# A change to a kernel

A Trainium2 kernel in raw Bass. Each change is traced through the code before it is run; then its result is given, and at the end why.

## The inputs

From the reference program:

~~~python
kernel_name = 'mk_gnn_resnorm_d4_gnn_r16_9fa0d0'
~~~

The reference program's inputs, by name, type and shape:

~~~text
x: float32 [6250, 64]
src: int32 [206250]
dst: int32 [206250]
edge_attr_64: float32 [206250, 64]
L0_gnn_W: float32 [64, 64]
L0_gnn_b: float32 [64]
L0_gnn_gamma: float32 [64]
L0_gnn_beta: float32 [64]
L1_gnn_Kv2v: float32 [4, 64, 64]
L1_gnn_Ke2v: float32 [4, 64, 64]
L1_gnn_Vv2v: float32 [4, 64, 64]
L1_gnn_Ve2v: float32 [4, 64, 64]
L1_gnn_Wu: float32 [4, 128, 128]
L1_gnn_bu: float32 [4, 128]
L1_gnn_ln_g: float32 [4, 128]
L1_gnn_ln_b: float32 [4, 128]
L1_gnn_Wm: float32 [4, 128, 64]
L1_gnn_bm: float32 [4, 64]
L1_gnn_mln_g: float32 [4, 64]
L1_gnn_mln_b: float32 [4, 64]
L1_gnn_Wc: float32 [256, 64]
L1_gnn_bc: float32 [64]
L1_gnn_bn_g: float32 [64]
L1_gnn_bn_b: float32 [64]
L2_gnn_W: float32 [64, 64]
L2_gnn_b: float32 [64]
L3_gnn_beta: float32 [1]
~~~

## The kernel

This version passes the check below. Parts that the changes do not touch are left out, as marked.

~~~python
from contextlib import ExitStack
import concourse.bass as bass
from concourse import mybir
F32 = mybir.dt.float32
BF16 = mybir.dt.bfloat16
I32 = mybir.dt.int32
ALU = mybir.AluOpType
ACT = mybir.ActivationFunctionType
AX = mybir.AxisListType.X
DVE = mybir.EngineType.DVE
PE = mybir.EngineType.PE
P = 128
N = 6250
E = 206250
D = 64
H = 4
G = 4
U = 4
T = -(-E // (P * U * G)) * U * G
NG = T // G
NBK = NG // U
NC = -(-N // P)
NP = NC * P
WIN = P
NW = NP + G * WIN
RUN = 256
RUNS = T * P // RUN
EDGES = NC + 1
PART = 10
NB = 7
BC = NC // NB
ROW1 = D + H * D
PAIR = D + 2 * H * D
SUM3 = D + 1
EPS = 1e-5
EPS1 = 128 * EPS
EPS_NORM = 1e-12
NBLK = -(-NP // 512)
TC = [min(P, T - i) for i in range(0, T, P)]
S = 8
R = T // S
SU = 4
KEY = 13
DUP = 256.0
DD = 7
CH_N = 392
GRP = 4 * CH_N
HALF = 2 * GRP
SLOTS = 4
NU = -(-NC // 2)
W_N = 448
WIDE = 2 * W_N
NQ = NP // WIDE
ASLOTS = 4
XB = 4
BIG = 1.0e30
ARENA = 26112
MAGIC = float(0x5F3759DF)
assert NBK % 2 == 1 and NC == NB * BC and EDGES % PART == 0
assert T == S * R and R % SU == 2 and NP == 2 * HALF and NP == NQ * WIDE and N + S <= NP and N < 1 << KEY
def steps(eng, body, n, first, last=0, u=U, spare=0):
    for g in range(first):
        body(g, g // u, g % u, False)
    with eng.Fori(first // u, (n - spare) // u) as k:
        for s in range(u):
            body(u * k + s, k, s, True)
    for g in range(n - spare, n + last):
        body(g, g // u, g % u, False)
def after(eng, semaphore, value):
    if not isinstance(value, int) or value > 0:
        eng.wait_ge(semaphore, value)
def gnn(nc, a, out):
    ctx = ExitStack()
    with ctx:
        def sb(name, shape, dt=F32):
            return ctx.enter_context(nc.sbuf_tensor(name, shape, dt))
        def sem(name):
            return ctx.enter_context(nc.semaphore(name))
        def dram(name, shape, dt=F32):
            return nc.dram_tensor(name, shape, dt, kind="Internal").ap()
# ... lines 81 to 88 left out
        acc = sb("acc", [P, 2, NW])
# ... lines 90 to 143 left out
        def view(words, shape, parts=(0, P), dt=F32):
            at = arena[parts[0]:parts[1], top[0]:top[0] + words]
            top[0] += words
            at = at if dt == F32 else at.bitcast(dt)
            if len(shape) > 1:
                names = "abcde"[:len(shape)]
                at = at.rearrange(f"p ({' '.join(names)}) -> p {' '.join(names)}",
                                  **dict(zip(names, shape)))
            return at
# ... lines 153 to 189 left out
        both = arena[:, 0:NP]
# ... lines 191 to 194 left out
        nh_t = view(NP, [NP])
        shift_b = view(NP // 2, [NP // 2]).bitcast(BF16)
        nh_b = view(NU * P, [NU, P])
        far_w = [arena[:, top[0] + i * WIDE:top[0] + (i + 1) * WIDE].bitcast(BF16).rearrange(
            "p (a n) -> p a n", a=2) for i in range(2)]
        expo = [view(WIDE, [2, W_N]) for _ in range(XB)]
        den_e, den_o = view(WIDE, [WIDE]), view(WIDE, [WIDE])
        nh_two = arena[:, top[0] - 6 * WIDE:top[0] - 6 * WIDE + 2 * NC * D].rearrange("p (c a d) -> p c a d", a=2, d=D)
        top[0] = ARENA - ASLOTS * 2 * WIDE
        assert nh_two.shape[0] == P and 2 * NC * D <= ARENA - ASLOTS * 2 * WIDE - (NP + NP // 2 + NU * P)
        blk_a = [view(2 * WIDE, [2, WIDE]) for _ in range(ASLOTS)]
        top[0] = 2 * G * WIN
        pair = [view(G * PAIR, [G, PAIR]) for _ in range(U)]
# ... lines 208 to 223 left out
        psum = ctx.enter_context(nc.psum_tensor("psum", [P, 8, 512], F32))
# ... lines 225 to 257 left out
            def __init__(self, tag, slots):
                self.blk_in = [sem(f"blk_in{tag}_{i}") for i in range(slots)]
                self.used = sem(f"blk_used{tag}")
                self.sums = sem(f"half_sums{tag}")
                self.taken = sem(f"half_taken{tag}")
# ... lines 263 to 266 left out
        m_peak = sem("m_peak")
        x_in = [sem(f"adj_x_in{i}") for i in range(ASLOTS)]
        x_dots = sem("x_dots")
        x_exp = sem("x_exp")
        x_prob = sem("x_prob")
        x_used = sem("x_used")
        x_even = sem("x_den_even")
        x_odd = sem("x_den_odd")
        x_merged = sem("x_merged")
        x_sums = sem("x_sums")
        x_taken = sem("x_taken")
        idx_ready = sem("idx_ready1")
        dst_ready = sem("dst_ready1")
        kv_in = [sem(f"kv_in{s}") for s in range(U)]
# ... lines 281 to 292 left out
        chain1 = sem("chain1")
# ... lines 294 to 299 left out
        gm_ready = sem("gm_ready")
        o_done = sem("o_done")
        o_taken = sem("o_taken")
        chain2 = sem("chain2")
        sums1 = sem("sums1")
        added1 = sem("added1")
        y_affine = sem("y_affine")
        msg_ready = sem("msg_ready")
        CH = 15
        C2 = 1
        block = ctx.enter_context(nc.Block())
        loads = [
            (dst_t[:, :], a["dst_t"]),
# ... lines 313 to 322 left out
        ALL_IN = 16 * len(loads)
# ... lines 324 to 334 left out
        def bases(engine, tiles):
            _, regs = nc.values_load_multi_w_load_instructions(
                tiles, engines=(engine,), min_val=0, max_val=N,
                skip_runtime_bounds_check_because="destinations are nodes")
            return regs
        def stream_heads(engine):
            return [bases(engine, dst_t[0:1, j * R:j * R + 1])[0] for j in range(1, S)]
        key_runs = key_lin.rearrange("(j r e) -> r j e", j=S, r=R)
        def strided(t):
            return t.rearrange("p (j r) -> p j r", j=S)
        def sides(u):
            return range(min(2, NC - 2 * u))
        def rows_of(side):
            return slice(side * D, (side + 1) * D)
        def span(q, i):
            return slice(q * WIDE + i * W_N, q * WIDE + (i + 1) * W_N)
        def halves_of(half, i):
            return slice(half * HALF + i * CH_N, half * HALF + (i + 1) * CH_N)
        def group_bases(engine, g):
            first = dst_t[0:1, bass.ds(g * G, U * G)].rearrange("p (u t) -> p u t", t=G)[:, :, 0]
            return bases(engine, first)
        def block_offsets(engine, g):
            _, regs = nc.values_load_multi_w_load_instructions(
                offs[0:1, bass.ds(g * G, U * G)], engines=(engine,), min_val=0, max_val=(G - 1) * WIN,
                skip_runtime_bounds_check_because="every node has an edge, so a tile begins at most a window on")
            return regs
        @block.vector
        def _(dve):
            V = nc.vector
            def link(ins, mark=None):
                vcount[0] += 1
                ins.then_inc(dve_step, 1)
                dve.wait_ge(dve_step, vcount[0])
                if mark:
                    marks[mark] = vcount[0]
            def act_done(name):
                dve.wait_ge(act_step, act_number[name])
            def wide(v):
                return v.unsqueeze(2).to_broadcast([P, NC, D])
            def rows_norm(dst, src, spare, name):
                total, mean = small[:, 0:NC], dn[:, :]
                link(V.tensor_reduce(total, src, AX, ALU.add))
                link(V.tensor_scalar(mean, total, 1.0 / D, None, ALU.mult))
                link(V.tensor_tensor(src, src, wide(mean), ALU.subtract))
                link(V.tensor_tensor(spare, src, src, ALU.mult))
                link(V.tensor_reduce(total, spare, AX, ALU.add))
                link(V.tensor_scalar(total, total, 1.0 / D, EPS, ALU.mult, ALU.add), mark=name)
                act_done(name)
                link(V.reciprocal(mean, total))
                link(V.tensor_tensor(dst, src, wide(mean), ALU.mult), mark=name + "_out")
            def bn_vectors(name, gamma, beta, src):
                sizes = [(i, min(512, N - i)) for i in range(0, N, 512)]
                for j, (i, n) in enumerate(sizes):
                    link(V.bn_stats(bn_out[0:D, j, :], src[:, i:i + n]))
                mean, var = small[0:D, 50:51], small[0:D, 51:52]
                scale, shift_ = small[0:D, 54:55], small[0:D, 56:57]
                link(V.bn_aggr(small[0:D, 50:52], bn_out[0:D, 0:len(sizes), :].rearrange("p a b -> p (a b)")))
                link(V.tensor_scalar(var, var, EPS, None, ALU.add), mark=name)
                act_done(name)
                link(V.reciprocal(small[0:D, 53:54], var))
                link(V.tensor_tensor(scale, small[0:D, 53:54], gamma, ALU.mult))
                link(V.tensor_tensor(small[0:D, 55:56], scale, mean, ALU.mult))
                link(V.tensor_tensor(shift_, beta, small[0:D, 55:56], ALU.subtract), mark=name + "_vec")
                return scale, shift_
            def evict(name, *ops):
                for b in range(NB):
                    dve.wait_ge(pe_batch, pe_number[name, b])
                    for op in ops:
                        link(op(slice(b * BC, (b + 1) * BC), node_ps[b % 2]), mark=f"{name}{b}")
            def spaced(ps, n):
                return ps[:, 0:BC * P].rearrange("p (c d) -> p c d", c=BC)[:, :, 0:n]
            def one_hot(dst, g):
                return V.tensor_tensor(
                    dst, rel[:, bass.ds(g * G, G)].unsqueeze(2).to_broadcast([P, G, WIN]),
                    iota_f[:, :].unsqueeze(1).to_broadcast([P, G, WIN]), ALU.is_equal)
# ... lines 410 to 423 left out
            def count(values, n, c, counts):
                vcount[0] += 1
                V.tensor_scalar(below[c % PART][:, 0:n], values, node_f[:, c:c + 1], 0.0, ALU.is_le, ALU.add,
                                accum_out=counts[:, c:c + 1]).then_inc(dve_step, 1)
# ... lines 428 to 494 left out
            def hot(g, k, s):
                after(dve, hot_kept[s % 2], 16 * (2 * k + s // 2))
                one_hot(hot_out[s % 2], g).then_inc(hot_made, 1)
# ... lines 498 to 523 left out
            for z in range(2):
                dve.wait_ge(hot_kept[z], 16 * (NG // 2))
                dve.wait_ge(keys_kept[z], 16 * (NG // 2))
            def take_halves(d, to):
                for half in range(2):
                    for i in range(8):
                        dve.wait_ge(d.sums, 16 * half + 8 + i + 1)
                        link(V.tensor_copy(to[:, halves_of(half, i)], psum[:, i, 0:CH_N]))
                        dve.sem_inc(d.taken, 1)
            def add_heads(at_, mark):
                for j, head in enumerate(stream_heads(DVE)):
                    own = at_[:, bass.ds(head, 1)]
                    link(V.tensor_tensor(own, own, at_[:, N + 1 + j:N + 2 + j], ALU.add), mark=mark)
            take_halves(dense0, both)
            add_heads(both, "heads0")
            for half in range(2):
                dve.wait_ge(pe_batch, pe_number["fold0", half])
                own = acc[0:D, 0, half * HALF:(half + 1) * HALF].rearrange("p (i n) -> p i n", n=CH_N)
                link(V.tensor_tensor(own, own, psum[0:D, :, 0:CH_N], ALU.add), mark=f"fold0{half}")
# ... lines 543 to 563 left out
            Q = G * H
            def halves(p):
                return p.rearrange("p t (a n) -> p t a n", a=2)
            def product(k, s):
                z = s % 2
                dve.wait_ge(kv_in[s], 64 * (k + 1))
                dve.wait_ge(keys_in[s], 16 * (k + 1))
                dve.wait_ge(q_in[z], 64 * (2 * k + s // 2 + 1))
                V.tensor_tensor(halves(pair[s][:, :, D:PAIR]), halves(pair[s][:, :, D:PAIR]),
                                q[z].unsqueeze(2).to_broadcast([P, G, 2, H * D]), ALU.mult).then_inc(products, 1)
            held = []
            def sweep1(i, k, s, inside):
                now = [inside or 0 <= i - lag < NG for lag in range(5)]
                z, odd = s % 2, (s + 1) % 2
                if now[4] and s == 0:
                    held[:] = group_bases(DVE, i - 4)
                def stats(t):
                    for h in range(H):
                        V.bn_stats(st[:, t * H + h, :], halves(pair[s][:, :, D:PAIR])[:, t, :, h * D:(h + 1) * D]
                                   ).then_inc(stats1, 1)
                def gate_m(h):
                    dve.wait_ge(m_done, H * (i - 1) + h + 1)
                    dve.wait_ge(gated, H * (i - 1) + h + 1)
                    V.scalar_tensor_tensor(gm[odd][:, h, :, :].rearrange("p t n -> p (t n)"),
                                           psum[:, 4 + h % 2, :], cols[:, 0, h:h + 1],
                                           gate[:, h % 2, :], ALU.add, ALU.mult).then_inc(gm_ready, 1)
                def add():
                    dve.wait_ge(sums1, 2 * (i - 3))
                    after(dve, added1, i - 4)
                    own = acc[:, :, bass.ds(held[s], G * WIN)]
                    V.tensor_tensor(own, own, psum[:, 0:2, :], ALU.add).then_inc(added1, 1)
                if now[0]:
                    after(dve, chain1, i * CH)
                    dve.wait_ge(products, i + 1)
                    stats(0)
                    stats(1)
                if now[1]:
# ... lines 601 to 612 left out
                def small_step(ins):
                    ins.then_inc(chain1, 1)
                    n[0] += 1
                def settle():
                    dve.wait_ge(chain1, i * CH + n[0])
                if now[0]:
                    dve.wait_ge(stats1, Q * (i + 1))
# ... lines 620 to 654 left out
                    product(k + (s + 1) // U, (s + 1) % U)
                if now[3]:
                    V.tensor_tensor(y[odd], o_sb[odd], root[:, Q:2 * Q].unsqueeze(2).to_broadcast([P, Q, D]),
                                    ALU.mult).then_inc(chain2, 1)
                if now[1]:
                    gate_m(3)
                if now[4]:
                    add()
            product(0, 0)
            steps(dve, sweep1, NG, 8, 4, spare=U)
            dve.wait_ge(added1, NG)
            act_done(f"fm{NBLK - 1}")
            dve.wait_ge(xn_in, 16)
            scale, shift_ = bn_vectors("bn1", vecs[:, 4:5], vecs[:, 5:6], fm)
            link(V.tensor_scalar(fm, fm, scale, shift_, ALU.mult, ALU.add))
            link(V.scalar_tensor_tensor(fm, fm, 0.01, fm, ALU.mult, ALU.max), mark="y1_f")
            evict("y1_n", lambda c, ps: V.tensor_tensor(xa[:, c, :], spaced(ps, D), xn[:, c, :], ALU.add))
            link(V.tensor_tensor(xa, xa, xn, ALU.add))
# ... lines 673 to 707 left out
            for n in range(NU * NQ):
# ... lines 709 to 713 left out
                V.tensor_tensor(own, own, psum[:, 4 * b:4 * b + 4, 0:W_N].rearrange("p (i a) n -> p a i n", a=2)[:, 0:z],
                                ALU.max).then_inc(m_peak, 1)
            dve.wait_ge(m_peak, NU * NQ)
            link(V.tensor_tensor(peak, peak, acc[:, 1, 0:NP], ALU.max))
            for j, head in enumerate(heads):
# ... lines 719 to 734 left out
            def prob(n):
                m, i = n // 2, n % 2
                z = len(sides(m % NU))
                if i == 0:
                    dve.wait_ge(x_in[m % ASLOTS], 16 * (m // ASLOTS + 1))
                dve.wait_ge(x_exp, n + 1)
                own = expo[n % XB][:, 0:z, :]
                V.scalar_tensor_tensor(own, own, BIG, blk_a[m % ASLOTS][:, 0:z, i * W_N:(i + 1) * W_N],
                                       ALU.min, ALU.mult).then_inc(x_prob, 1)
            def sum_odd(n):
                m, i = n // 2, n % 2
                u, w = m % NU, m // NU
                if 2 * u + 1 == NC:
                    dve.wait_ge(x_odd, n)
                    dve.sem_inc(x_odd, 1)
                else:
                    dve.wait_ge(x_prob, n + 1)
                    own, new = den_o[:, i * W_N:(i + 1) * W_N], expo[n % XB][:, 1, :]
                    if u == 0:
                        after(dve, x_merged, w)
                        V.tensor_copy(own, new).then_inc(x_odd, 1)
                    else:
                        dve.wait_ge(x_odd, n - 1)
                        V.tensor_tensor(own, own, new, ALU.add).then_inc(x_odd, 1)
                if u == NU - 1 and i == 1:
                    dve.wait_ge(x_odd, n + 1)
                    dve.wait_ge(x_even, n + 1)
                    V.tensor_tensor(acc[:, 1, w * WIDE:(w + 1) * WIDE], den_e, den_o, ALU.add).then_inc(x_merged, 1)
            last = 2 * NU * NQ
            for n in range(last):
                prob(n)
                if n >= 1:
                    sum_odd(n - 1)
            sum_odd(last - 1)
            dve.wait_ge(x_taken, NQ)
            dve.wait_ge(x_merged, NQ)
            add_heads(acc[:, 1, 0:NP], "den3")
            add_heads(acc[:, 0, 0:NP], "heads3")
            for b in range(NB):
                dve.wait_ge(pe_batch, pe_number["y3_n", b])
# ... lines 775 to 783 left out
        def _(act):
            A = nc.scalar
            def dve_done(mark):
                act.wait_ge(dve_step, marks[mark])
            def root(mark, v):
                dve_done(mark)
                A.activation(v, v, ACT.Sqrt).then_inc(act_step, 1)
            root("deg", dn[:, :])
            dve_done("dinv")
            A.dma_start(dinv_flat.rearrange("(p c) -> p c", c=NC), dn[:, :]).then_inc(dinv_out, 16)
            act.wait_ge(dinv_out, 16)
            A.dma_start(dinv_cols, dinv_flat.rearrange("(o n) -> o n", o=1).to_broadcast([D, NP])).then_inc(dinv_in, 16)
            dve_done("bm_parts")
# ... lines 797 to 802 left out
            A.dma_start(key_lin[full:T * P].rearrange("(t e) -> t e", e=P), turned[0:TC[-1], T // P, :]).then_inc(lin_out, 16)
            act.wait_ge(lin_out, 32)
            for r in range(2):
                A.dma_start(key_rows[r], key_runs[r:r + 1].to_broadcast([P, S, P])).then_inc(rows_in[r], 16)
            def keys_out(g, k, s, inside):
                z = s % 2
                after(act, keys_kept[z], 16 * (2 * k + s // 2))
                for j in range(2):
                    act.wait_ge(keys0_done, 2 * g + j + 1)
                    A.activation(keys0[z][:, 2 * j * H * D:2 * (j + 1) * H * D], psum[:, 2 + 2 * z + j, :],
                                 ACT.Copy).then_inc(keys0_out, 1)
            steps(act, keys_out, NG, U)
            root("bn0", small[0:D, 51:52])
            dve_done("bn0_vec")
            A.activation(fm, fm, ACT.Relu, bias=small[0:D, 56:57], scale=small[0:D, 54:55]).then_inc(act_step, 1)
            root("ln0", small[:, 0:NC])
            dve_done("sweep1")
            def sweep1(i, k, s, inside):
                now = [inside or 0 <= i - lag < NG for lag in range(3)]
                z, odd = s % 2, (s + 1) % 2
                def norm(g, slot, z, h):
                    after(act, alpha_t, H * g + h - 1)
                    for t in range(G):
                        at_ = pair[slot][:, t, D:PAIR].rearrange("p (a n) -> p a n", a=2)[:, :, h * D:(h + 1) * D]
                        to = normal[h % 2][:, t, :].rearrange("p (a d) -> p a d", a=2)
                        n = t * H + h
                        A.activation(to, at_, ACT.Identity, bias=shift[z][:, n:n + 1],
                                     scale=rstd[z][:, n:n + 1]).then_inc(normed, 1)
                def sigmoid(h):
                    act.wait_ge(alpha_t, H * (i - 1) + h + 1)
                    after(act, gm_ready, H * (i - 1) + h - 1)
                    A.activation(gate[:, h % 2, :], psum[:, 2 + h % 2, :], ACT.Sigmoid,
                                 bias=cols[:, 2, h:h + 1], scale=cols[:, 1, h:h + 1]).then_inc(gated, 1)
                def take_o(j):
                    act.wait_ge(o_done, 2 * (i - 2) + j + 1)
                    pair = slice(2 * j * H, 2 * (j + 1) * H)
                    ps = psum[:, 6, :].rearrange("p (q d) -> p q d", d=D)
                    A.activation(o_sq[z][:, pair, 0:D], ps, ACT.Square, scale=(P / D) ** 0.5)
                    A.activation(o_sb[z][:, pair, :], ps, ACT.Copy).then_inc(o_taken, 1)
                if now[1]:
                    norm(i - 1, (s + 3) % U, odd, 1)
                    sigmoid(0)
                    norm(i - 1, (s + 3) % U, odd, 2)
                if now[0]:
                    act.wait_ge(xt_turned, i + 1)
                    after(act, m_done, H * (i - 3))
                    A.activation(xt[s][0:D].rearrange("p t n -> p (t n)"), psum[0:D, 7, :],
                                 ACT.Copy).then_inc(xt_ready, 1)
                if now[1]:
                    sigmoid(1)
                    norm(i - 1, (s + 3) % U, odd, 3)
                    sigmoid(2)
                if now[2]:
                    after(act, chain2, C2 * (i - 3))
                    take_o(0)
                if now[1]:
                    sigmoid(3)
                if now[0]:
                    act.wait_ge(chain1, CH * (i + 1))
                    norm(i, s, z, 0)
                if now[2]:
                    take_o(1)
            steps(act, sweep1, NG, 4, 2)
            for i in range(NBLK):
                act.wait_ge(pe_batch, pe_number["wc", i])
                n = min(512, NP - 512 * i)
                A.activation(fm[:, 512 * i:512 * i + n], psum[0:D, i % 4, 0:n], ACT.Identity,
                             bias=vecs[:, 3:4]).then_inc(act_step, 1)
            root("bn1", small[0:D, 51:52])
            root("ln1", small[:, 0:NC])
# ... lines 873 to 875 left out
            for n in range(NU * NQ):
                z = len(sides(n // NQ))
                act.wait_ge(m_in[n % ASLOTS], 16 * (n // ASLOTS + 1))
                after(act, m_dots, n - 1)
                A.activation(far_w[n % 2][:, 0:z, :], blk_a[n % ASLOTS][:, 0:z, :], ACT.Relu, bias=one_col[:, 0:1],
                             scale=-1.0).then_inc(m_far, 1)
            def take(w):
                act.wait_ge(x_sums, 4 * (w + 1))
                A.activation(acc[:, 0, w * WIDE:(w + 1) * WIDE].rearrange("p (i n) -> p i n", i=2), psum[:, 6:8, 0:W_N],
                             ACT.Copy).then_inc(x_taken, 1)
            act.wait_ge(shift_in, 32)
            for n in range(2 * NU * NQ):
                z, b = len(sides(n // 2 % NU)), n % 3
                act.wait_ge(x_dots, n + 1)
                after(act, x_used, n - XB + 1)
                after(act, x_even, n - XB + 1)
                after(act, x_odd, n - XB + 1)
                A.activation(expo[n % XB][:, 0:z, :], psum[:, 2 * b:2 * b + z, 0:W_N], ACT.Exp).then_inc(x_exp, 1)
                if n % (2 * NU) == 1 and n > 2 * NU:
                    take(n // (2 * NU) - 1)
            take(NQ - 1)
            root("ln3", small[:, 0:NC])
        @block.tensor
        def _(pe):
            M = nc.tensor
            def dve_done(mark):
                pe.wait_ge(dve_step, marks[mark])
            def node_pass(name, op):
                for b in range(NB):
                    if b >= 2:
                        dve_done(f"{name}{b - 2}")
                    for j in range(BC):
                        last = op(b * BC + j, node_ps[b % 2], j)
                    last.then_inc(pe_batch, 1)
            def to_nodes(src, n):
                return lambda c, ps, j: M.transpose(ps[:, j * P:j * P + n], src[0:n, c, :], ident[0:n, 0:n])
            def to_features(src):
                return lambda c, ps, j: M.transpose(ps[0:D, j * P:(j + 1) * P], src[:, c, :], ident[:, :])
            def times(w, n):
                return lambda c, ps, j: M.matmul(ps[:, j * n:(j + 1) * n], fm_c[:, c, :], w, start=True, stop=True)
# ... lines 916 to 929 left out
            for c, n in enumerate(TC):
                if c >= 4:
                    dve_done(f"key_turn{c - 4}")
                M.transpose(psum[0:n, 4 + c % 4, 0:P], key_t[:, c * P:c * P + n], ident[:, :]).then_inc(pe_batch, 1)
            def keys(g, k, s, inside):
                z = s % 2
                pe.wait_ge(edge0_in[z], 16 * (2 * k + s // 2 + 1))
                for j in range(2):
                    after(pe, keys0_out, 2 * (g - 2) + j + 1)
                    for t in range(2):
                        last = M.matmul(psum[:, 2 + 2 * z + j, t * H * D:(t + 1) * H * D],
                                        edge0[z][:, 2 * j + t, :], ke[D:P, :], start=True, stop=True)
                    last.then_inc(keys0_done, 1)
            dve_done(f"key_turn{len(TC) - 1}")
            steps(pe, keys, NG, U)
            pe.wait_ge(keys0_out, 2 * NG)
            def dense(d):
                for half in range(2):
                    for u in range(NU):
                        for piece in range(2):
# ... lines 950 to 964 left out
                            else:
                                pe.wait_ge(d.sums, 16 * half + 8 * (u - NU + 2) + 4 * (piece + 1))
                                pe.sem_inc(d.used, 1)
            dense(dense0)
# ... lines 969 to 983 left out
            def sweep1(i, k, s, inside):
# ... lines 985 to 989 left out
                def turn_x():
                    pe.wait_ge(kv_in[s], 64 * (k + 1))
                    after(pe, xt_ready, i)
                    pe.sem_inc(turn_go, 1)
                    for t in range(G):
                        last = M.transpose(psum[0:D, 7, t * P:(t + 1) * P], pair[s][:, t, 0:D], ident[:, :])
                    last.then_inc(xt_turned, 1)
                def turn(h):
                    pe.wait_ge(normed, G * (H * (i - 1) + h + 1))
                    after(pe, gated, H * (i - 1) + h - 1)
                    for t in range(G):
                        last = M.transpose(psum[:, 2 + h % 2, t * P:(t + 1) * P],
                                           normal[h % 2][:, t, :], ident[:, :])
                    last.then_inc(alpha_t, 1)
                def m_u(h):
                    pe.wait_ge(xt_ready, i)
                    pe.wait_ge(ea_in[prev], 16 * ((i - 1) // U + 1) if isinstance(i, int) else 16 * (k + (s + 3) // U))
                    after(pe, gm_ready, H * (i - 1) + h - 1)
                    M.matmul(psum[:, 4 + h % 2, :], wvu[:, h, :], xt[prev].rearrange("p t n -> p (t n)"),
                             start=True, stop=True).then_inc(m_done, 1)
                def o_pair(j):
                    after(pe, o_taken, 2 * (i - 2) + j)
                    M.matmul(psum[:, 6, :], ones3[:, :], bm_parts[:, :], start=True, stop=False)
                    pe.wait_ge(gm_ready, H * (i - 1))
                    for t in range(2):
                        at_ = t * H * D
                        for h in range(H):
                            last = M.matmul(psum[:, 6, at_ + h * D:at_ + (h + 1) * D], gm[z][:, h, 2 * j + t, :],
                                            wm[:, h, :], start=False, stop=t * H + h == 2 * H - 1)
                    last.then_inc(o_done, 1)
                def clear_sums():
                    after(pe, added1, i - 4)
                    for half in range(2):
                        M.matmul(psum[:, half, :], zero_row[0:1, :], zero_row[0:1, 0:1].to_broadcast([1, G * WIN]),
                                 start=True, stop=False)
                def sums(j):
                    pe.wait_ge(hot_in[z], 16 * (2 * (k - 1) + s // 2 + 1))
                    pe.wait_ge(msg_ready, i - 3)
                    for t in (2 * j, 2 * j + 1):
                        for half in range(2):
                            last = M.matmul(psum[:, half, bass.ds(held[G * s + t], WIN)],
                                            msg[z][:, t * H + 2 * half:t * H + 2 * half + 2, :].rearrange("p h d -> p (h d)"),
                                            onehot[z][:, t, :], start=False, stop=t == G - 1)
                    last.then_inc(sums1, 1)
                if now[0]:
                    turn_x()
# ... lines 1036 to 1052 left out
                if now[2]:
                    o_pair(1)
                if now[4]:
                    sums(1)
            held = []
            steps(pe, sweep1, NG, 8, 4)
            pe.wait_ge(added1, NG)
            for i in range(NBLK):
                n = min(512, NP - 512 * i)
                if i >= 4:
                    pe.wait_ge(act_step, act_number[f"fm{i - 4}"])
                for j in range(2):
                    last = M.matmul(psum[0:D, i % 4, 0:n], wc[:, j, :], acc[:, j, 512 * i:512 * i + n],
                                    start=j == 0, stop=j == 1)
# ... lines 1067 to 1076 left out
            def folded(c, ps, j):
                return M.matmul(ps[:, j * P:j * P + D], acc_c[:, c, :], fold[:, :], start=True, stop=True)
            def folded_den(c, ps, j):
                folded(c, ps, j)
                return M.matmul(ps[:, j * P + D:j * P + SUM3], den_c[:, c, :], one_col[:, :], start=True, stop=True)
# ... lines 1082 to 1086 left out
            def dots(u, at_, bank, alone):
                for side in sides(u):
                    last = M.matmul(psum[:, bank + side, 0:W_N], nh_b[rows_of(side), u, :], nh_t[rows_of(side), at_],
                                    start=True, stop=alone)
                return last
# ... lines 1092 to 1112 left out
            def scores(n):
                m, i, b = n // 2, n % 2, n % 3
                u, w = m % NU, m // NU
                after(pe, x_exp, n - 2)
                dots(u, span(w, i), 2 * b, False)
                for side in sides(u):
                    last = M.matmul(psum[:, 2 * b + side, 0:W_N], ones_b[rows_of(side), :], shift_b[rows_of(side), span(w, i)],
                                    start=False, stop=True)
                last.then_inc(x_dots, 1)
# ... lines 1122 to 1149 left out
        def _(pool):
            K = nc.gpsimd
# ... lines 1152 to 1163 left out
            def gather(dst, table, idx, landed):
                pool.sem_inc(gather_go, 1)
                for t in range(G):
                    K.indirect_dma_start(out=dst[:, t, :], out_offset=None, in_=table,
                                         in_offset=bass.IndirectOffsetOnAxis(ap=idx[:, t:t + 1], axis=0)
                                         ).then_inc(landed, 16)
            def next_block(blk, r, landed, copied):
                for s in range(U):
                    after(pool, landed[s], 64 * (blk - 1))
                K.tensor_copy(idx_blk[r][:, :], src_t[:, bass.ds(blk * U * G, U * G)]).then_inc(copied, 1)
            def blocks(body, landed, copied, first=1):
                def pair_of(kk, inside):
                    for r in range(2):
                        blk = 2 * kk + r
                        pool.wait_ge(copied, blk + 1)
                        for s in range(U):
                            if s == U // 2 and (inside or blk + 1 < NBK):
                                next_block(blk + 1, (r + 1) % 2, landed, copied)
                            body(blk * U + s, s, idx_blk[r][:, s * G:(s + 1) * G])
                        if not inside and blk + 1 == NBK:
                            break
                next_block(0, 0, landed, copied)
                for kk in range(first):
                    pair_of(kk, False)
                with pool.Fori(first, NBK // 2) as kk:
                    pair_of(kk, True)
                pair_of(NBK // 2, False)
            def put(r, k, s, inside):
                pool.wait_ge(cells_ready, r + 1)
                for j in range(S):
                    q = j // (S // 2)
                    if j % (S // 2) == 0:
                        after(pool, put_done[q], 16 * (S // 2) * r)
                        pool.sem_inc(put_go, 1)
                    K.indirect_dma_start(out=adj, out_offset=bass.IndirectOffsetOnAxis(ap=put_idx[s][:, j:j + 1], axis=0),
                                         in_=put_val[s][:, j:j + 1], in_offset=None, compute_op=ALU.add
                                         ).then_inc(put_done[q], 16)
                pool.sem_inc(reused, 1)
            pool.wait_ge(filled, 16 * 2 * NC)
            steps(pool, put, R, SU, u=SU, spare=2)
            pool.wait_ge(dve_step, marks["sweep1"])
            def affine(g, z):
                y4 = y[z].rearrange("p (t h) d -> p t (h d)", t=G)
                pool.wait_ge(chain2, C2 * (g + 1))
                K.tensor_tensor(y4, y4, mg[:, :].unsqueeze(1).to_broadcast([P, G, H * D]),
                                ALU.mult).then_inc(y_affine, 1)
                pool.wait_ge(y_affine, 2 * g + 1)
                K.tensor_tensor(y4, y4, mb[:, :].unsqueeze(1).to_broadcast([P, G, H * D]),
                                ALU.add).then_inc(y_affine, 1)
            Q = G * H
            def sweep1(g, s, idx):
                z = s % 2
                after(pool, q_in[z], 64 * (g // 2) if isinstance(g, int) else (g - z) * 32)
                K.tensor_copy(idx_dst[z][:, :], dst_t[:, bass.ds(g * G, G)]).then_inc(dst_ready, 1)
                after(pool, normed, Q * (g - 3))
                after(pool, xt_turned, g - 3)
                gather(pair[s][:, :, 0:ROW1], table1, idx, kv_in[s])
                pool.wait_ge(dst_ready, g + 1)
                after(pool, products, g - 1)
                gather(q[z], table1q, idx_dst[z], q_in[z])
                if not isinstance(g, int) or g >= 5:
                    affine(g - 5, 1 - z)
            blocks(sweep1, kv_in, idx_ready, 2)
            for g in range(NG, NG + 5):
                affine(g - 5, (g - 5) % 2)
            for n in range(2 * NU * NQ):
                m, i = n // 2, n % 2
                u, w = m % NU, m // NU
                pool.wait_ge(x_prob, n + 1)
                own, new = den_e[:, i * W_N:(i + 1) * W_N], expo[n % XB][:, 0, :]
                if u == 0:
                    after(pool, x_merged, w)
                    K.tensor_copy(own, new).then_inc(x_even, 1)
                else:
                    pool.wait_ge(x_even, n - 1)
                    K.tensor_tensor(own, own, new, ALU.add).then_inc(x_even, 1)
        @block.sync
        def _(sp):
            def dve_done(mark):
                sp.wait_ge(dve_step, marks[mark])
            for dst, src in loads:
                sp.dma_start(dst, src).then_inc(s_load, 16)
# ... lines 1246 to 1250 left out
            for c in range(NC):
                for half in range(2):
                    sp.dma_start(adj_rows[:, c, half * HALF:(half + 1) * HALF], zeros).then_inc(filled, 16)
            dve_done("deg")
            def whole_group(kept, g):
                if isinstance(g, int):
                    return kept[g, :, :]
                return kept[bass.ds(g, 1), :, :].rearrange("o p n -> (o p) n")
            def keep(g, k, s, inside):
                z = s % 2
                after(sp, keys0_done, 2 * (g - 1))
                sp.dma_start(edge0[z].rearrange("p t n -> p (t n)"), a["edge_t"][:, bass.ds(g * G * P, G * P)]
                             ).then_inc(edge0_in[z], 16)
                if inside or g >= 1:
                    send(g - 1, 1 - z)
            def send(g, z):
                sp.wait_ge(hot_made, g + 1)
                sp.dma_start(whole_group(kept_hot, g), hot_out[z].rearrange("p t w -> p (t w)")
                             ).then_inc(hot_kept[z], 16)
                sp.wait_ge(keys0_out, 2 * (g + 1))
                sp.dma_start(whole_group(kept_keys, g), keys0[z]).then_inc(keys_kept[z], 16)
            def key_tiles(r, k, s, inside):
                if inside or r >= 2:
                    sp.wait_ge(dedup, DD * (r - 2) + 1)
                    sp.dma_start(key_rows[s % 2], key_runs[bass.ds(r, 1)].to_broadcast([P, S, P])
                                 ).then_inc(rows_in[s % 2], 16)
                keep(2 * r, 2 * k + s // 2, 2 * (s % 2), inside)
                keep(2 * r + 1, 2 * k + s // 2, 2 * (s % 2) + 1, True)
            steps(sp, key_tiles, R, SU, u=SU, spare=2)
            send(NG - 1, 1)
            def pair_rows(u, at_):
                return adj_rows[:, 2 * u:2 * u + len(sides(u)), at_]
            def blocks_in(d):
                for half in range(2):
                    for u in range(NU):
                        for piece in range(2):
                            n = (half * NU + u) * 2 + piece
                            after(sp, d.used, n - SLOTS + 1)
                            at_ = half * HALF + piece * GRP
                            sp.dma_start(blk[n % SLOTS][:, 0:len(sides(u)), :], pair_rows(u, slice(at_, at_ + GRP))
                                         ).then_inc(d.blk_in[n % SLOTS], 16)
            for z in range(2):
                sp.wait_ge(hot_kept[z], 16 * (NG // 2))
                sp.wait_ge(keys_kept[z], 16 * (NG // 2))
            sp.wait_ge(dedup, DD * R)
            for q in range(2):
# ... lines 1297 to 1306 left out
            Q = G * H
            def edges(g, k, s, inside):
                if inside or g >= 6:
                    z = s % 2
# ... lines 1311 to 1313 left out
                if inside or g < NG:
                    after(sp, normed, Q * (g - 3))
                    sp.dma_start(pair[s][:, :, ROW1:PAIR], whole_group(kept_keys, g).rearrange("p (t n) -> p t n", t=G)
                                 ).then_inc(keys_in[s], 16)
                    after(sp, m_done, H * (g - 3))
                    sp.dma_start(xt[s][D:P].rearrange("p t n -> p (t n)"),
                                 a["edge_t"][:, bass.ds(g * G * P, G * P)]).then_inc(ea_in[s], 16)
            steps(sp, edges, NG, 8, 6)
            sp.wait_ge(added1, NG)
            sp.dma_start(xn, table1.rearrange("(p c) d -> p c d", c=NC)[:, :, 0:D]).then_inc(xn_in, 16)
            dve_done("y1_f")
            blocks_in(dense2)
            def block_a(u, q, slot, landed):
                sp.dma_start(blk_a[slot][:, 0:len(sides(u)), :], pair_rows(u, slice(q * WIDE, (q + 1) * WIDE))
                             ).then_inc(landed[slot], 16)
            sp.wait_ge(dense2.used, 4 * NU)
            for n in range(NU * NQ):
                after(sp, m_far, n - ASLOTS + 1)
                block_a(n // NQ, n % NQ, n % ASLOTS, m_in)
            sp.wait_ge(m_far, NU * NQ)
            for m in range(ASLOTS):
                block_a(m % NU, m // NU, m, x_in)
# ... lines 1336 to 1341 left out
            for m in range(ASLOTS, NU * NQ):
                sp.wait_ge(x_prob, 2 * (m - ASLOTS + 1))
                block_a(m % NU, m // NU, m % ASLOTS, x_in)
            dve_done("ln3_out")
# ... lines 1346 to 1350 left out
def kernel(**inputs):
# ... lines 1352 to 1356 left out
    def get(name):
        return np.asarray(inputs[name])
    def c(v):
        return np.ascontiguousarray(v)
# ... lines 1361 to 1383 left out
    aps = {n: nc.dram_tensor("in_" + n, v.shape, mybir.dt.from_np(v.dtype), kind="ExternalInput").ap()
           for n, v in arrays.items()}
    out = nc.dram_tensor("out", (N, D), F32, kind="ExternalOutput").ap()
# ... lines 1387 to 1390 left out
~~~

## The check

Each version is built for the chip and then run in the instruction-level simulator with its race detector on. The run must end, and the outputs must be finite and agree with the reference within bounds. A version can fail by a data race, a semaphore race, a deadlock, NaN or inf, wrong values, a read of memory that it has not written, or a refusal by the build. The simulator fills memory that was never written with NaN and refuses most reads of bytes that still belong to an earlier tile. The race detector takes semaphore waits and drains, with what follows from them, as order. Queue order serves between TensorE's matmuls and transposes, except in the row-tile case below; on another engine it does not order a compute instruction's write after an earlier compute instruction's read, whatever the distance. It also counts as data races, when nothing orders them, two engines on one PSUM bank and 32-partition quadrant, reads included; two matmuls from different row tiles of one tiling mode into one bank and quadrant; and two Pool instructions in which different Q7 cores both read or both write the same 16 partitions, the cores being counted from each operand's start partition. A wait on an engine's compute instruction covers its earlier compute instructions. Most reads of SBUF or PSUM bytes last written under another tensor's name are refused, padding included.

## Change 1, to the kernel above

~~~diff
--- before.py
+++ after.py
@@ -9,6 +9,7 @@
 AX = mybir.AxisListType.X
 DVE = mybir.EngineType.DVE
 PE = mybir.EngineType.PE
+ACTE = mybir.EngineType.Activation
 P = 128
 N = 6250
 E = 206250
@@ -198,7 +199,7 @@
         far_w = [arena[:, top[0] + i * WIDE:top[0] + (i + 1) * WIDE].bitcast(BF16).rearrange(
             "p (a n) -> p a n", a=2) for i in range(2)]
         expo = [view(WIDE, [2, W_N]) for _ in range(XB)]
-        den_e, den_o = view(WIDE, [WIDE]), view(WIDE, [WIDE])
+        den = view(2 * WIDE, [2, WIDE])
         nh_two = arena[:, top[0] - 6 * WIDE:top[0] - 6 * WIDE + 2 * NC * D].rearrange("p (c a d) -> p c a d", a=2, d=D)
         top[0] = ARENA - ASLOTS * 2 * WIDE
         assert nh_two.shape[0] == P and 2 * NC * D <= ARENA - ASLOTS * 2 * WIDE - (NP + NP // 2 + NU * P)
@@ -270,8 +271,7 @@
         x_exp = sem("x_exp")
         x_prob = sem("x_prob")
         x_used = sem("x_used")
-        x_even = sem("x_den_even")
-        x_odd = sem("x_den_odd")
+        x_den = sem("x_den")
         x_merged = sem("x_merged")
         x_sums = sem("x_sums")
         x_taken = sem("x_taken")
@@ -303,6 +303,7 @@
         chain2 = sem("chain2")
         sums1 = sem("sums1")
         added1 = sem("added1")
+        carried = sem("carried")
         y_affine = sem("y_affine")
         msg_ready = sem("msg_ready")
         CH = 15
@@ -587,11 +588,12 @@
                     V.scalar_tensor_tensor(gm[odd][:, h, :, :].rearrange("p t n -> p (t n)"),
                                            psum[:, 4 + h % 2, :], cols[:, 0, h:h + 1],
                                            gate[:, h % 2, :], ALU.add, ALU.mult).then_inc(gm_ready, 1)
-                def add():
+                def carry():
                     dve.wait_ge(sums1, 2 * (i - 3))
                     after(dve, added1, i - 4)
-                    own = acc[:, :, bass.ds(held[s], G * WIN)]
-                    V.tensor_tensor(own, own, psum[:, 0:2, :], ALU.add).then_inc(added1, 1)
+                    after(dve, carried, i - 4)
+                    own = acc[:, :, bass.ds(held[s], 1)]
+                    V.tensor_tensor(own, own, psum[:, 0:2, 0:1], ALU.add).then_inc(carried, 1)
                 if now[0]:
                     after(dve, chain1, i * CH)
                     dve.wait_ge(products, i + 1)
@@ -659,10 +661,11 @@
                 if now[1]:
                     gate_m(3)
                 if now[4]:
-                    add()
+                    carry()
             product(0, 0)
             steps(dve, sweep1, NG, 8, 4, spare=U)
             dve.wait_ge(added1, NG)
+            dve.wait_ge(carried, NG)
             act_done(f"fm{NBLK - 1}")
             dve.wait_ge(xn_in, 16)
             scale, shift_ = bn_vectors("bn1", vecs[:, 4:5], vecs[:, 5:6], fm)
@@ -741,31 +744,28 @@
                 own = expo[n % XB][:, 0:z, :]
                 V.scalar_tensor_tensor(own, own, BIG, blk_a[m % ASLOTS][:, 0:z, i * W_N:(i + 1) * W_N],
                                        ALU.min, ALU.mult).then_inc(x_prob, 1)
-            def sum_odd(n):
+            def add_weights(n):
                 m, i = n // 2, n % 2
                 u, w = m % NU, m // NU
-                if 2 * u + 1 == NC:
-                    dve.wait_ge(x_odd, n)
-                    dve.sem_inc(x_odd, 1)
+                z = len(sides(u))
+                dve.wait_ge(x_prob, n + 1)
+                own, new = den[:, 0:z, i * W_N:(i + 1) * W_N], expo[n % XB][:, 0:z, :]
+                if u == 0:
+                    after(dve, x_merged, w)
+                    V.tensor_copy(own, new).then_inc(x_den, 1)
                 else:
-                    dve.wait_ge(x_prob, n + 1)
-                    own, new = den_o[:, i * W_N:(i + 1) * W_N], expo[n % XB][:, 1, :]
-                    if u == 0:
-                        after(dve, x_merged, w)
-                        V.tensor_copy(own, new).then_inc(x_odd, 1)
-                    else:
-                        dve.wait_ge(x_odd, n - 1)
-                        V.tensor_tensor(own, own, new, ALU.add).then_inc(x_odd, 1)
+                    dve.wait_ge(x_den, n - 1)
+                    V.tensor_tensor(own, own, new, ALU.add).then_inc(x_den, 1)
                 if u == NU - 1 and i == 1:
-                    dve.wait_ge(x_odd, n + 1)
-                    dve.wait_ge(x_even, n + 1)
-                    V.tensor_tensor(acc[:, 1, w * WIDE:(w + 1) * WIDE], den_e, den_o, ALU.add).then_inc(x_merged, 1)
+                    dve.wait_ge(x_den, n + 1)
+                    V.tensor_tensor(acc[:, 1, w * WIDE:(w + 1) * WIDE], den[:, 0, :], den[:, 1, :], ALU.add
+                                    ).then_inc(x_merged, 1)
             last = 2 * NU * NQ
             for n in range(last):
                 prob(n)
                 if n >= 1:
-                    sum_odd(n - 1)
-            sum_odd(last - 1)
+                    add_weights(n - 1)
+            add_weights(last - 1)
             dve.wait_ge(x_taken, NQ)
             dve.wait_ge(x_merged, NQ)
             add_heads(acc[:, 1, 0:NP], "den3")
@@ -818,8 +818,10 @@
             root("ln0", small[:, 0:NC])
             dve_done("sweep1")
             def sweep1(i, k, s, inside):
-                now = [inside or 0 <= i - lag < NG for lag in range(3)]
+                now = [inside or 0 <= i - lag < NG for lag in range(5)]
                 z, odd = s % 2, (s + 1) % 2
+                if now[4] and s == 0:
+                    held[:] = group_bases(ACTE, i - 4)
                 def norm(g, slot, z, h):
                     after(act, alpha_t, H * g + h - 1)
                     for t in range(G):
@@ -862,7 +864,13 @@
                     norm(i, s, z, 0)
                 if now[2]:
                     take_o(1)
-            steps(act, sweep1, NG, 4, 2)
+                if now[4]:
+                    act.wait_ge(sums1, 2 * (i - 3))
+                    after(act, added1, i - 4)
+                    A.activation(acc[:, :, 1:NW][:, :, bass.ds(held[s], G * WIN - 1)], psum[:, 0:2, 1:G * WIN],
+                                 ACT.Copy).then_inc(added1, 1)
+            held = []
+            steps(act, sweep1, NG, 8, 4)
             for i in range(NBLK):
                 act.wait_ge(pe_batch, pe_number["wc", i])
                 n = min(512, NP - 512 * i)
@@ -888,8 +896,7 @@
                 z, b = len(sides(n // 2 % NU)), n % 3
                 act.wait_ge(x_dots, n + 1)
                 after(act, x_used, n - XB + 1)
-                after(act, x_even, n - XB + 1)
-                after(act, x_odd, n - XB + 1)
+                after(act, x_den, n - XB + 1)
                 A.activation(expo[n % XB][:, 0:z, :], psum[:, 2 * b:2 * b + z, 0:W_N], ACT.Exp).then_inc(x_exp, 1)
                 if n % (2 * NU) == 1 and n > 2 * NU:
                     take(n // (2 * NU) - 1)
@@ -1019,6 +1026,7 @@
                     last.then_inc(o_done, 1)
                 def clear_sums():
                     after(pe, added1, i - 4)
+                    after(pe, carried, i - 4)
                     for half in range(2):
                         M.matmul(psum[:, half, :], zero_row[0:1, :], zero_row[0:1, 0:1].to_broadcast([1, G * WIN]),
                                  start=True, stop=False)
@@ -1057,6 +1065,7 @@
             held = []
             steps(pe, sweep1, NG, 8, 4)
             pe.wait_ge(added1, NG)
+            pe.wait_ge(carried, NG)
             for i in range(NBLK):
                 n = min(512, NP - 512 * i)
                 if i >= 4:
@@ -1226,17 +1235,6 @@
             blocks(sweep1, kv_in, idx_ready, 2)
             for g in range(NG, NG + 5):
                 affine(g - 5, (g - 5) % 2)
-            for n in range(2 * NU * NQ):
-                m, i = n // 2, n % 2
-                u, w = m % NU, m // NU
-                pool.wait_ge(x_prob, n + 1)
-                own, new = den_e[:, i * W_N:(i + 1) * W_N], expo[n % XB][:, 0, :]
-                if u == 0:
-                    after(pool, x_merged, w)
-                    K.tensor_copy(own, new).then_inc(x_even, 1)
-                else:
-                    pool.wait_ge(x_even, n - 1)
-                    K.tensor_tensor(own, own, new, ALU.add).then_inc(x_even, 1)
         @block.sync
         def _(sp):
             def dve_done(mark):
@@ -1320,6 +1318,7 @@
                                  a["edge_t"][:, bass.ds(g * G * P, G * P)]).then_inc(ea_in[s], 16)
             steps(sp, edges, NG, 8, 6)
             sp.wait_ge(added1, NG)
+            sp.wait_ge(carried, NG)
             sp.dma_start(xn, table1.rearrange("(p c) d -> p c d", c=NC)[:, :, 0:D]).then_inc(xn_in, 16)
             dve_done("y1_f")
             blocks_in(dense2)
~~~

### Trace

1. The hunks, in order.
- `ACTE` names the Activation engine.
- `den_e`, `den_o` become one view `den`, shape [P, 2, WIDE], in `arena`.
- `x_even` and `x_odd` become `x_den`.
- New semaphore `carried`.
- VectorE `add` becomes `carry`: one column of `acc`, read from `psum[:, 0:2, 0:1]`, banks 0 and 1. It increments `carried`.
- VectorE calls `carry` and waits `carried >= NG` after the loop.
- `sum_odd` becomes `add_weights`, which sums both sides on VectorE; touches `den`, `expo`, `x_den`, `x_merged`, `acc[:, 1]`.
- ScalarE `sweep1`: `now` has 5 lags, and `held` is loaded from `dst_t`.
- ScalarE copies `psum[:, 0:2, 1:G * WIN]` into `acc` and increments `added1`; `steps(act, sweep1, NG, 8, 4)`.
- The Exp waits on `x_den`.
- TensorE `clear_sums` and the TensorE tail also wait on `carried`.
- The GpSimd `den_e` loop is removed.
- SP also waits `carried >= NG`.

2. Constants. T = ceil(206250 / 2048) * 16 = 101 * 16 = 1616, NG = 404, NBK = 101, which is odd as asserted. NC = 49, NP = 6272, NW = 6784, NU = 25, WIDE = 896, NQ = 7, G * WIN = 512.

3. Does `den` move anything? The two old views took 896 words each, one after the other; the new view takes 1792 from the same start. `top[0]` ends at the same value, so `nh_two` stays put. All are views of `arena`, so no tensor name changes.

4. Is the ScalarE loop shaped correctly? `steps(act, sweep1, 404, 8, 4)` runs i = 0..7 unrolled, Fori k = 2..100 for i = 8..403, then i = 404..407. `now[4]` is first true at i = 4, where s = 0, so `held` is loaded for groups 0..3 before its first use. At i = 404, s = 0 loads groups 400..403. The copy runs for i = 4..407, 404 times, so `added1` reaches NG. `carry` runs for the same i, so `carried` reaches 404 too. `dst_t` is read after `dve_done("sweep1")`, long after its load.

5. Are the new operands legal and in bounds? ScalarE may read PSUM and write SBUF; both are fp32. `acc[:, :, 1:NW]` has 6783 columns, and the largest base 6250 plus 511 is 6761, inside. Whether the builder accepts `values_load` on `ACTE` cannot be read from the printed code; the Trainium skill does not say.

6. Who touches banks 0 and 1 for group g = i - 4?
- TensorE: `clear_sums`, then `sums(0)` and `sums(1)`, each ending `then_inc(sums1, 1)`. So `sums1` is 2(g + 1) = 2(i - 3) once the group is complete.
- VectorE `carry`: `dve.wait_ge(sums1, 2 * (i - 3))`, `after(dve, added1, i - 4)`, `after(dve, carried, i - 4)`, then a read of `psum[:, 0:2, 0:1]` on all 128 partitions.
- ScalarE: `act.wait_ge(sums1, 2 * (i - 3))`, `after(act, added1, i - 4)`, then a read of `psum[:, 0:2, 1:G * WIN]` on all 128 partitions.

7. Are the reads ordered against TensorE? At i = 5 `clear_sums` waits `added1 >= 1` and `carried >= 1`, which are both reads of group 0. At i = 407 it waits for 403 on both. The next write follows both reads, and each read follows its write through `sums1`.

8. Are the two reads ordered against each other by their own waits? At i = 4 both wait `sums1 >= 2`; the `after` values are 0, so those waits are skipped. At i = 200 both wait `sums1 >= 394` and `added1 >= 196`. The ScalarE copy at step i raises `added1` to i - 3, while `carry` asks only for i - 4, the previous group's copy. ScalarE never waits on `carried`. No direct edge exists in either direction.

9. Is there an indirect edge from `carry(i)` to the copy(i)? `carry` is the last VectorE instruction of step i. A wait on a VectorE instruction covers it only if that instruction is `carry(i)` itself or comes later, in step i + 1 or after. ScalarE waits in step i: `chain1 >= CH * (i + 1)` is met by the small steps of step i, issued before `carry`. `gm_ready >= H * (i - 1) + 2` in `sigmoid(3)` is met by `gate_m(1)` of step i. Through TensorE, `sums1 >= 2 * (i - 3)` is something `carry(i)` itself waits for, so it cannot follow `carry(i)`. `take_o(1)` waits on `o_pair(1)`, issued before `sums(1)`. None of these covers `carry(i)`.

10. Is there one from the copy(i) to `carry(i)`? The copy is the last ScalarE instruction of step i. VectorE's `gate_m(3)` waits `gated >= H * (i - 1) + 4`, from `sigmoid(3)` of step i, issued before the copy. Lines 601 to 612 and 620 to 654 are left out, but the diff does not alter them. A wait there on ScalarE's step i + 1 would form a cycle, because that step waits `chain1 >= CH * (i + 2)` from VectorE's step i + 1.

11. The Trainium skill, "PSUM — Partial Sum Buffer", states that a ScalarE read and a VectorE read of one bank and quadrant collide, even on disjoint columns. The check counts the same pair as a data race. Column 0 and columns 1..511 share banks 0 and 1 on all four quadrants. The pair is unordered from group 0 at i = 4, whatever the schedule.

12. Do the `acc` writes conflict? `carry(i)` touches column base(g); the copy(i) writes base(g) + 1 to base(g) + 511, which is disjoint. `carry(i + 1)` reads base(g + 1), which the copy(i) may have written, and waits `added1 >= i - 3`. The copy(i + 1) follows `carry(i)` through `clear_sums` and `sums1`. The overwrite is right only if edges are sorted by destination, so that those columns held no earlier group's sums; the lines that prepare `acc` are left out. Any error there would surface after step 11's pair.

13. Can the sweep deadlock? The copy(i) needs `sums(1)` of step i, which TensorE issues last in its step. The printed TensorE waits on ScalarE in step i (`normed`, `gated`, `o_taken`, `xt_ready`) are met by work issued before the copy, and `added1 >= i - 4` by the previous step. No cycle appears in the printed lines.

14. Does `add_weights` cover the removed GpSimd waits? Those were `x_prob`, `x_merged` and `x_even`. For n = 0 and 1, u = 0 copies both sides. At n = 2 it waits `x_den >= 1`, the write of the same half at n = 0. At n = 48 and 49, u = 24 and z = 1, so only side 0 is added. The merge at n = 49 waits `x_den >= 50`, and n = 50 waits `x_merged >= 1`. The Exp at n waits `x_den >= n - 3`, the read of the same `expo` slot at n - 4. At n = 349 the merge brings `x_merged` to 7. This part is ordered.

15. Weighing. Step 11's unordered ScalarE and VectorE reads of banks 0 and 1 are certain once the kernel builds, and they arise at the first group of `sweep1`. A build refusal of the new ScalarE addressing is only possible, and wrong values would come later. The forecast is a data race, a PSUM bank conflict.

Verdict before the run: it fails with a data race (chance of passing: 4 in 100).

### Result

The version failed with a data race.

~~~text
PsumBankConflict: PSUM bank conflict (core 0): DVE READ(psum) and the earlier Activation READ(psum) both use PSUM bank 0, partitions 0-31, and nothing orders them: the earlier instruction is Activation instruction #926 and engine DVE is only synchronized with Activation instructions through #919.
Prior Instruction I-6312 : ACT Activation out=[dt.float32@acc_set:R[Activation_tmp_6310][[13568, 128], [6784, 2], [1, 511]]] in=[dt.float32@psum_set+1:[[4096, 128], [512, 2], [1, 511]], 0, 1, 0] func=ActivationFunctionType.Copy  update:S[added1]++1
Current Instruction I-1583 : DVE TensorTensor out=[dt.float32@acc_set:R[DVE_tmp_1586][[13568, 128], [6784, 2]]] in=[dt.float32@acc_set:R[DVE_tmp_1586][[13568, 128], [6784, 2]], dt.float32@psum_set:[[4096, 128], [512, 2]]] op=AluOpType.add  update:S[carried]++1
~~~

## Trying a fix

Steps 8 to 11 found this fault. The message's Activation #926, which updates `added1`, is the copy; its DVE TensorTensor, which updates `carried`, is `carry`. DVE is synchronized only through #919. One edge is missing: the copy should await the same group's `carried`.

~~~diff
--- before.py
+++ after.py
@@ -867,4 +867,5 @@
                 if now[4]:
                     act.wait_ge(sums1, 2 * (i - 3))
+                    act.wait_ge(carried, i - 3)
                     after(act, added1, i - 4)
                     A.activation(acc[:, :, 1:NW][:, :, bass.ds(held[s], G * WIN - 1)], psum[:, 0:2, 1:G * WIN],
~~~

`carry` of step i raises `carried` to i - 3, so the copy now reads banks 0 and 1 after it. `carry` needs only the previous copy and earlier work of step i, so no cycle is visible; left-out VectorE lines could still hide one. The next `carry` waits for the counted `carried`. Overwriting columns of `acc` remains a values risk, likely sound with sorted destinations. A pass is expected. Chance of passing: 86 in 100.

The patched version passed the check.

The run confirms that the one added wait clears the race and that the left-out lines hold no cycle; the patched version was not run on a chip. It is a cure: the two reads of banks 0 and 1 can no longer overlap. Because `carry` ends VectorE's step i, the wait also holds the copy, and ScalarE's step i + 1 behind it, until VectorE's step i is done. The edge could also stand in `carry`, as `dve.wait_ge(added1, i - 3)`; that was not tried. The waits on `carried` in TensorE and SP are now implied by `added1`.

## Why change 1 failed

The rule comes from the Trainium skill, "PSUM — Partial Sum Buffer": two engines on one bank and quadrant collide, read against read and on disjoint columns too. In the kernel before the change, `add` on VectorE was the sweep's only printed reader of those banks, so its wait on `sums1` and the wait on `added1` in `clear_sums` were enough.

A chip would be harmed whenever the reads overlap: that page reports status 1004 and wrong read data (not run).

The trace in hindsight. Steps 8 and 11 decided it, by the real cause. Step 10 is false in "A wait there on ScalarE's step i + 1 would form a cycle": the `chain1` wait stands late in that step, after four `sigmoid` and three `norm` calls, which it does not hold. The message closes that doubt instead, since VectorE had no order behind the copy. Steps 7, 10, 12 and 13 rested on left-out lines. The build accepted step 5's addressing. The patched version keeps step 12's overwriting copy and step 14's `add_weights` unchanged and passes, so neither fails this check. It also bears out step 13: even with one more wait in front of the copy, the sweep ends.

To carry over. When the evacuation of a PSUM tile is split between ScalarE and VectorE by columns, check the pair by bank and quadrant: a shared wait on the producer does not order the two readers. Where they share a bank and quadrant, one read must be ordered after the other for the same trip, by a wait on its increment or through other waits. Otherwise split the tile by bank or quadrant, or let one engine do both reads.
